# A change to a kernel

A Trainium2 kernel in Tile. Each change is traced through the code before it is run; then its result is given, and at the end why.

## The inputs

From the reference program:

~~~python
kernel_name = 'mk_prb_d1_jaxref_r4_309c20'
def setup_inputs(seed: int=0):
    np.random.seed(seed)
    _w = jnp.asarray
    def _L0_attn_setup():
        import jax, jax.numpy as jnp
        import numpy as np
        B, T, C = (8, 256, 512)
        def wkv(time_decay, time_first, k, v):
            w = -jnp.exp(time_decay)
            u = time_first
            b, t, c = k.shape
            k_t = jnp.transpose(k, (1, 0, 2))
            v_t = jnp.transpose(v, (1, 0, 2))
            def step(carry, kv):
                p, q, o = carry
                kt, vt = kv
                no = jnp.maximum(o, u + kt)
                A = jnp.exp(o - no)
                Bc = jnp.exp(u + kt - no)
                y = (A * p + Bc * vt) / (A * q + Bc)
                no2 = jnp.maximum(w + o, kt)
                A2 = jnp.exp(w + o - no2)
                B2 = jnp.exp(kt - no2)
                return ((A2 * p + B2 * vt, A2 * q + B2, no2), y)
            init = (jnp.zeros((b, c), k.dtype), jnp.zeros((b, c), k.dtype), jnp.full((b, c), -1e+38, k.dtype))
            _, y = jax.lax.scan(step, init, (k_t, v_t))
            return jnp.transpose(y, (1, 0, 2))
        key = jax.random.key(seed)
        k1, k2, k3, k4, k5 = jax.random.split(key, 5)
        x = jax.random.normal(k1, (B, T, C), dtype=jnp.float32)
        W_rvk = jax.random.normal(k2, (3 * C, C), dtype=jnp.float32) / np.sqrt(C).astype(np.float32)
        W_out = jax.random.normal(k3, (C, C), dtype=jnp.float32) / np.sqrt(C).astype(np.float32)
        time_decay = jax.random.normal(k4, (C,), dtype=jnp.float32) * 0.1
        time_first = jax.random.normal(k5, (C,), dtype=jnp.float32) * 0.1
        return {'x': x, 'W_rvk': W_rvk, 'W_out': W_out, 'time_decay': time_decay, 'time_first': time_first}
    _L0_attn_in = _L0_attn_setup()
    def _L0_ffn_setup():
        import jax, jax.numpy as jnp
        import numpy as np
        B, S, H = (2, 512, 512)
        INTER = 256
        N_ROUTED = 8
        ZERO = 4
        TOTAL = N_ROUTED + ZERO
        TOP_K = 2
        SCALE = 1.5
        key = jax.random.key(seed)
        k0, k1, k2, k3, k4, k5 = jax.random.split(key, 6)
        w = 0.02
        return {'hidden_states': jax.random.normal(k0, (B, S, H), jnp.float32), 'classifier_w': jax.random.normal(k1, (TOTAL, H), jnp.float32) * w, 'e_score_correction_bias': jax.random.normal(k2, (TOTAL,), jnp.float32) * w, 'gate_w': jax.random.normal(k3, (N_ROUTED, INTER, H), jnp.float32) * w, 'up_w': jax.random.normal(k4, (N_ROUTED, INTER, H), jnp.float32) * w, 'down_w': jax.random.normal(k5, (N_ROUTED, H, INTER), jnp.float32) * w}
    _L0_ffn_in = _L0_ffn_setup()
    _d = {'L0_attn_x': _L0_attn_in['x'], 'L0_attn_W_rvk': _L0_attn_in['W_rvk'], 'L0_attn_W_out': _L0_attn_in['W_out'], 'L0_attn_time_decay': _L0_attn_in['time_decay'], 'L0_attn_time_first': _L0_attn_in['time_first'], 'L0_ffn_classifier_w': _L0_ffn_in['classifier_w'], 'L0_ffn_e_score_correction_bias': _L0_ffn_in['e_score_correction_bias'], 'L0_ffn_gate_w': _L0_ffn_in['gate_w'], 'L0_ffn_up_w': _L0_ffn_in['up_w'], 'L0_ffn_down_w': _L0_ffn_in['down_w']}
    _x0 = _d['L0_attn_x']
    _d['L0_attn_x'] = jax.random.normal(jax.random.fold_in(jax.random.key(seed), 1), (1, 2048, 512), dtype=_x0.dtype)
    del _x0
    return _d
~~~

## The kernel

This version passes the check below. Parts that the changes do not touch are left out, as marked.

~~~python
from contextlib import ExitStack
import numpy as np
import concourse.bass as bass
import concourse.tile as tile
from concourse import mybir
from concourse._compat import with_exitstack
from concourse.masks import make_identity, make_upper_triangular
F32 = mybir.dt.float32
BF16 = mybir.dt.bfloat16
I32 = mybir.dt.int32
U16 = mybir.dt.uint16
AF = mybir.ActivationFunctionType
ALU = mybir.AluOpType
AX = mybir.AxisListType
SP = mybir.EngineType.SP
P = 128
T = 2048
C = 512
CC = C // P
TB = 512
NTB = T // TB
NJ = TB // P
NT = T // P
E = 8
ET = 12
INTER = 256
IC = INTER // P
SCALE = 1.5
EPS = 1e-5
LOW = -3.0e38
O_INIT = -1.0e38
MIXED = 2
GROUP = 32
TILES = 23
MIXED_AT = (3, 7)
MAX_TILES = 40
FAR = 8192.0
NV = 5
HALF = TB // 2
QW = 32
@with_exitstack
def layer(ctx: ExitStack, tc: tile.TileContext, x, w_rvk, w_out, decay, first, cls, ebias, gu, down, out):
    nc = tc.nc
    def pool(name, bufs, **kw):
        return ctx.enter_context(tc.tile_pool(name=name, bufs=bufs, **kw))
    const = pool("const", 1)
    keep = pool("keep", 1)
    xyp = pool("xy", 5)
    ewp = pool("ew", 3)
    gathered = pool("gathered", 3)
    rows = pool("rows", 3)
    basep = pool("base", 3)
    small = pool("small", 2)
    kvp = pool("kv", 5)
    erp = pool("er", 6)
    sump = pool("sums", 1)
    five = pool("five", 2)
    dram = pool("dram", 1, space=bass.MemoryType.DRAM)
    psum = dict(space=bass.MemoryType.PSUM)
    ps_o = pool("ps_o", 2, **psum)
    early = ExitStack()
    ps_mm, ps_gu, ps_tr = (
        early.enter_context(tc.tile_pool(name=name, bufs=2, **psum)) for name in ("ps_mm", "ps_gu", "ps_tr")
    )
    banks = {}
    def change_banks():
        early.close()
        for name, n in (("gu", 1), ("p2", 1), ("p1", 2), ("p3", 1), ("pr", 1)):
            banks[name] = pool(f"ps_{name}", n, **psum)
    def bank(name, label, shape=(TB,)):
        return banks[name].tile([P, *shape], F32, tag=name, name=label)
    routing = ExitStack()
    rp = routing.enter_context(tc.tile_pool(name="route", bufs=1))
    xs = dram.tile([T, C], F32, tag="xs", name="xs")
    xt = {}
    def load_x(b):
        if b < 3:
            t = ewp.tile([P, NJ, C], F32, tag="gw", name=f"x{b}")
        else:
            t = xyp.tile([P, NJ, C], F32, tag="xy", name=f"x{b}")
        for j in range(NJ):
            i = b * NJ + j
            nc.sync.dma_start(t[:, j, :], x[i * P : (i + 1) * P, :])
            xt[i] = t[:, j, :]
    wrvk_sb = {}
    def load_w(n):
        wrvk_sb[n] = keep.tile([P, CC, C], F32, tag=f"wrvk{n}", name=f"wrvk{n}")
        nc.sync.dma_start(wrvk_sb[n], w_rvk[n])
    load_x(0)
    load_w(0)
    cls_sb = const.tile([P, CC, QW], F32, tag="cls", name="cls_sb")
    nc.sync.dma_start(cls_sb, cls)
    load_x(1)
    load_x(2)
    load_x(3)
    load_w(2)
    load_w(1)
    bias_sb = const.tile([P, ET], F32, tag="bias", name="bias_sb")
    nc.sync.dma_start(bias_sb, ebias.partition_broadcast(P))
    wdec = const.tile([P, CC], F32, tag="wdec", name="wdec")
    nc.sync.dma_start(wdec, decay)
    first_sb = const.tile([P, CC], F32, tag="first", name="first_sb")
    nc.sync.dma_start(first_sb, first)
    wout_sb = keep.tile([P, CC, C], F32, tag="wout", name="wout_sb")
    nc.sync.dma_start(wout_sb, w_out)
    def store_xn(b):
        for j in range(NJ):
            i = b * NJ + j
            nc.sync.dma_start(xs[i * P : (i + 1) * P, :], xt[i])
    ones = const.tile([P, P], BF16, tag="ones", name="ones")
    nc.vector.memset(ones, 1.0)
    blank = basep.tile([P, C], F32, tag="base", name="blank")
    nc.gpsimd.memset(blank, 0.0)
    def begin_output():
        nc.gpsimd.tensor_copy(spare[:, 1:2], mx[:, 0:1])
        for b in range(NTB):
            bs = slice(b * TB, (b + 1) * TB)
            nc.gpsimd.dma_start(out[bs, :], x[bs, :])
        nc.gpsimd.dma_start(out[T:, :], blank)
    ident = const.tile([P, P], F32, tag="ident", name="ident")
    make_identity(nc, ident)
    eps_sb = const.tile([P, 2], F32, tag="eps", name="eps_sb")
    nc.gpsimd.memset(eps_sb[:, 0:1], EPS)
    halves = const.tile([P, 2, ET], F32, tag="halves", name="halves")
    by_half = ident.rearrange("p (t c e) -> p t c e", t=2, c=2)
    nc.gpsimd.tensor_add(halves, by_half[:, :, 0, :ET], by_half[:, :, 1, :ET])
    before = const.tile([P, P], BF16, tag="before", name="before")
    make_upper_triangular(nc, before, 1.0, diag=False)
    rank = const.tile([P, ET], F32, tag="rank", name="rank")
    for n in range(ET):
        nc.gpsimd.memset(rank[:, n : n + 1], float(ET - n))
    def iota(shape, pattern, cm, tag, dt, base=0):
        i32 = rp.tile([P, *shape], I32, tag=f"{tag}_i", name=f"{tag}_i")
        nc.gpsimd.iota(i32, pattern=pattern, base=base, channel_multiplier=cm)
        t = const.tile([P, *shape], dt, tag=tag, name=tag)
        nc.gpsimd.tensor_copy(t, i32)
        return t
# ... lines 138 to 145 left out
    vals = rp.tile([P, 2, NT // 2, NV, 2], BF16, tag="vals", name="vals")
# ... lines 147 to 150 left out
    one8 = rp.tile([P, E], F32, tag="one8", name="one8")
    nc.gpsimd.memset(one8, 1.0)
    hotb = rp.tile([P, NT + 1, E], BF16, tag="hotb", name="hotb")
    nc.gpsimd.memset(hotb[:, NT, :], 0.0)
    state = []
    for c in range(CC):
        s = const.tile([P, 5], F32, tag=f"state{c}", name=f"state{c}")
# ... lines 158 to 161 left out
    mv = const.tile([P, NT, 2], F32, tag="mv", name="mv")
    rstd = const.tile([P, NT], F32, tag="rstd", name="rstd")
    shift = const.tile([P, NT], F32, tag="shift", name="shift")
    xnT = {}
    pl = ps_o.tile([P, NT, ET], F32, tag="o", name="pl")
    def norm(b, js=range(NJ)):
        n = len(js)
        at = slice(b * NJ + js[0], b * NJ + js[0] + n)
        tag = f"{b}_{js[0]}"
        for j in js:
            i = b * NJ + j
            st = small.tile([P, 6], F32, tag="st", name=f"st{i}")
# ... lines 174 to 176 left out
        ve = small.tile([P, n], F32, tag="ve", name=f"ve{tag}")
        nc.vector.tensor_scalar_add(ve, var, EPS)
        sd = small.tile([P, n], F32, tag="sd", name=f"sd{tag}")
        nc.scalar.activation(sd, var, AF.Sqrt, bias=eps_sb[:, 0:1])
        r0 = small.tile([P, n], F32, tag="r0", name=f"r0{tag}")
        nc.vector.reciprocal(r0, sd)
        sq = small.tile([P, n], F32, tag="sq", name=f"sq{tag}")
# ... lines 184 to 197 left out
    def turn_block(b, js=range(NJ)):
        if js[0] == 0:
            xnT[b] = xyp.tile([P, CC, TB], F32, tag="xy", name=f"xnT{b}")
        cols = slice(js[0] * P, (js[-1] + 1) * P)
        for c in range(CC):
            if c % 2 == 0:
                pt = ps_tr.tile([P, TB], F32, tag="tr", name=f"pt{b}_{c}_{js[0]}")
            else:
                pt = ps_gu.tile([P, TB], F32, tag="gu", name=f"pt{b}_{c}_{js[0]}")
            for j in js:
                nc.tensor.transpose(pt[:, j * P : (j + 1) * P], xt[b * NJ + j][:, c * P : (c + 1) * P], ident)
            nc.scalar.copy(xnT[b][:, c, cols], pt[:, cols])
    first_r = {}
    def half_r(c, h):
        if h == 0:
            first_r[c] = ps_mm.tile([P, TB], F32, tag="mm", name=f"pr0_{c}")
# ... lines 214 to 223 left out
        if h == 1:
            kvr[0, c, "r"] = erp.tile([P, TB], F32, tag="r", name=f"r0_{c}")
            nc.scalar.copy(kvr[0, c, "r"], first_r[c])
    lgs = {}
    def logits(b):
        lg = ps_tr.tile([P, HALF], F32, tag="tr", name=f"lg{b}")
# ... lines 230 to 240 left out
        lgs[b] = rows.tile([P, HALF], F32, tag="rb", name=f"lgs{b}")
        nc.scalar.copy(lgs[b], lg)
    def add_halves(b):
        block = pl[:, b * NJ : (b + 1) * NJ, :].rearrange("p (t j) e -> p t j e", t=2)
        for j in range(2):
            nc.tensor.matmul(
                block[:, :, j, :], lgs[b][:, j * P : (j + 1) * P], halves, start=True, stop=True
            )
    yT, kvr = {}, {}
    def project_r(b, c):
        n = f"{b}_{c}"
        ps = ps_mm.tile([P, TB], F32, tag="mm", name=f"pr{n}")
        for k in range(CC):
            nc.tensor.matmul(
                ps,
                wrvk_sb[0][:, k, c * P : (c + 1) * P],
                xnT[b][:, k, :],
                start=(k == 0),
                stop=(k == CC - 1),
            )
            if k < CC - 1:
                yield
        kvr[b, c, "r"] = erp.tile([P, TB], F32, tag="r", name=f"r{n}")
        nc.scalar.copy(kvr[b, c, "r"], ps)
        yield
    def scan(b, c):
        n = f"{b}_{c}"
        s = state[c]
        w, cf = wdec[:, c : c + 1], cfac[:, c : c + 1]
        k = kvr[b, c, "k"]
        if c == 0:
            yT[b] = xyp.tile([P, CC, TB], F32, tag="xy", name=f"yT{b}")
        obv = wk1.tile([P, 3, TB + 1], F32, tag="obv", name=f"obv{n}")
        nc.vector.tensor_copy(obv[:, :, 0:1], s[:, 0:3].unsqueeze(2))
        o, bs, bvs = (obv[:, m, 0:TB] for m in range(3))
        o2, b2, bv = (obv[:, m, 1 : TB + 1] for m in range(3))
        nc.vector.tensor_tensor_scan(o2, w.to_broadcast([P, TB]), k, s[:, 0:1], ALU.add, ALU.max)
        a2 = wk1.tile([P, TB], F32, tag="a2", name=f"a2{n}")
        nc.vector.scalar_tensor_tensor(a2, o, w, o2, ALU.add, ALU.subtract)
        nc.vector.tensor_sub(b2, k, o2)
        yield
        nc.scalar.activation(a2, a2, AF.Exp)
        nc.scalar.activation(b2, b2, AF.Exp)
        yield
        v = kvr[b, c, "v"]
        sums = wk1.tile([P, 2, TB], F32, tag="sums", name=f"sums{n}")
        sq, sp = sums[:, 0, :], sums[:, 1, :]
        nc.vector.tensor_tensor_scan(sq, bs, a2, s[:, 3:4], ALU.add, ALU.mult)
        nc.vector.tensor_mul(bv, b2, v)
        nc.vector.tensor_tensor_scan(sp, bvs, a2, s[:, 4:5], ALU.add, ALU.mult)
        er = kvr[b, c, "r"]
        nc.scalar.activation(er, er, AF.Exp, scale=-1.0)
        num = yT[b][:, c, :]
        if b + 1 < NTB:
            nc.vector.tensor_copy(s[:, 0:3].unsqueeze(2), obv[:, :, TB : TB + 1])
            nc.vector.tensor_copy(s[:, 3:5].unsqueeze(2), sums[:, :, TB - 1 : TB])
        nc.vector.scalar_tensor_tensor(sq, b2, cf, sq, ALU.mult, ALU.add)
        nc.vector.scalar_tensor_tensor(er, er, 1.0, sq, ALU.add, ALU.mult)
        nc.vector.scalar_tensor_tensor(num, bv, cf, sp, ALU.mult, ALU.add)
        yield
        def divide(h):
            hs = slice(h * HALF, (h + 1) * HALF)
            nc.vector.reciprocal(er[:, hs], er[:, hs])
            if h == 1:
                nc.vector.tensor_mul(num, num, er)
        for h in range(2):
            divisions.append(lambda h=h: divide(h))
            if (b, c) in units[-3:]:
                divide_some(len(divisions))
                yield
    divisions = []
    def divide_some(n):
        for _ in range(min(n, len(divisions))):
            divisions.pop(0)()
    wsum = {}
    left, owed = {}, []
    def weights(m, k):
        return wrvk_sb[m][:, 2 * k : 2 * k + 2, :]
    def sum_weights():
        for n in (2, 3, 4):
            wsum[n] = sump.tile([P, 2, C], F32, tag=f"T{n}", name=f"T{n}")
        nc.vector.tensor_sub(wsum[3], weights(1, 1), weights(1, 0))
        nc.vector.tensor_add(wsum[2], wsum[3], weights(2, 0))
        nc.vector.tensor_sub(wsum[4], weights(2, 1), wsum[2])
    def sum_first_weights():
        wsum[1] = weights(1, 0)
        nc.vector.tensor_sub(wsum[1], weights(1, 0), weights(2, 0))
    rsum = {}
    def r_weights(k, n):
        both = wrvk_sb[0][:, 2 * k : 2 * k + 2, :].rearrange("p k (q w n) -> p k q w n", q=2, w=2)
        return both[:, :, :, 1 - n, :]
    def sum_r_weights(first):
        def new(n):
            t = sump.tile([P, TB], F32, tag=f"R{n}", name=f"R{n}")
            rsum[n] = t.rearrange("p (k q n) -> p k q n", k=2, q=2)
        if first:
            new(3)
            rsum[1] = r_weights(0, 1)
            nc.vector.tensor_sub(rsum[3], r_weights(1, 1), r_weights(0, 1))
            nc.vector.tensor_sub(rsum[1], r_weights(0, 1), r_weights(0, 0))
        else:
            new(2)
            new(4)
            nc.vector.tensor_add(rsum[2], rsum[3], r_weights(0, 0))
            nc.vector.tensor_sub(rsum[4], r_weights(1, 0), rsum[2])
    def part(b, k, t):
        return xnT[b][:, 2 * k : 2 * k + 2, t * HALF : (t + 1) * HALF]
    def sum_tokens(b, n):
        S = {}
        if b in left:
            S = left[b]
        left[b] = S
        S[n] = sump.tile([P, 2, HALF], F32, tag=f"S{n}", name=f"S{n}_{b}")
        if n == 1:
            nc.vector.tensor_add(S[1], part(b, 0, 1), part(b, 1, 1))
        elif n == 2:
            nc.vector.tensor_sub(S[2], S[1], part(b, 0, 0))
        elif n == 3:
            nc.vector.tensor_sub(S[3], part(b, 0, 0), part(b, 0, 1))
        else:
            nc.vector.tensor_sub(S[4], part(b, 1, 0), S[2])
    def factors(b, n):
        return {
            1: lambda: (part(b, 0, 0), weights(2, 0)),
            2: lambda: (part(b, 1, 0), weights(2, 1)),
            3: lambda: (left[b][4], weights(1, 1)),
            4: lambda: (part(b, 1, 1), wsum[4]),
            5: lambda: (left[b][1], wsum[1]),
            6: lambda: (left[b][2], wsum[2]),
            7: lambda: (left[b][3], wsum[3]),
        }[n]()
    def r_factors(b, n):
        w = {
            1: lambda: r_weights(0, 0),
            2: lambda: r_weights(1, 0),
            3: lambda: r_weights(1, 1),
            4: lambda: rsum[4],
            5: lambda: rsum[1],
            6: lambda: rsum[2],
            7: lambda: rsum[3],
        }[n]()
        return factors(b, n)[0], w
    def sevens(b, c, with_r):
        n = f"{b}_{c}"
        t, ps = {}, {}
        def place(pool_, name, c_, role):
            t[role] = kvr[b, c_, name] = pool_.tile([P, TB], F32, tag=name, name=f"{name}{b}_{c_}")
            return t[role]
        def at(m):
            which = {2: "p2", 3: "p3", 5: "p3"}.get(m, "p1")
            if with_r and which != "p2":
                ps.setdefault("pr", None)
                if ps["pr"] is None:
                    ps["pr"] = bank("pr", f"pr{n}")
                h = which == "p3"
                return ps["pr"][:, h * HALF : (h + 1) * HALF]
            if m in (1, 2, 5) and not banks:
                pool_, tag = {"p1": (ps_mm, "mm"), "p2": (ps_gu, "gu"), "p3": (ps_tr, "tr")}[which]
                ps[which] = pool_.tile([P, TB], F32, tag=tag, name=f"{which}_{n}")
            elif m in (1, 2, 5):
                ps[which] = bank(which, f"{which}{'r' if with_r else ''}_{n}")
            return ps[which][:, :HALF]
        def multiply(m):
            dst = at(m)
            if with_r:
                a, w = r_factors(b, m)
                rows_ = lambda k: w[:, k, c // 2, :]
            else:
                a, w = factors(b, m)
                rows_ = lambda k: w[:, k, c * P : (c + 1) * P]
            first = m in (1, 2) or (m == 5 and not with_r)
            for k in range(2):
                nc.tensor.matmul(
                    dst,
                    rows_(k),
                    a[:, k, :],
                    start=(first and k == 0),
                    stop=(k == 1),
                    skip_group_check=True,
                )
            return dst
        def next_sums(*ns):
            if c == CC - 1 and 0 < b < NTB - 1:
                for m in ns:
                    owe(lambda m=m: sum_tokens(b + 1, m))
        pool_, k_at, v_at = (erp, ("r", c + 1), ("r", c)) if with_r else (kvp, ("k", c), ("v", c))
        def m1():
            src = multiply(1)
            nc.scalar.copy(place(pool_, *k_at, "k")[:, :HALF], src)
        def m6():
            src = multiply(6)
            nc.scalar.copy(place(pool_, *v_at, "v")[:, :HALF], src)
        def m5():
            src = multiply(5)
            if (b, c) in ((0, 2), (0, 3)):
                t["more"] = sump.tile([P, TB], F32, tag=f"R{2 * c - 2}", name=f"more{n}")
            else:
                t["more"] = five.tile([P, TB], F32, tag="more", name=f"more{'r' if with_r else ''}{n}")
            nc.scalar.copy(t["more"][:, HALF:], src)
        def m2():
            src = multiply(2)
            owe(lambda: nc.vector.tensor_add(t["k"][:, :HALF], t["k"][:, :HALF], src))
        def m7():
            src = multiply(7)
            nc.scalar.copy(t["v"][:, HALF:], src)
        def m4():
            src = multiply(4)
            nc.scalar.copy(t["k"][:, HALF:], src)
        def m3():
            src = multiply(3)
            nc.scalar.copy(t["more"][:, :HALF], src)
            owe(lambda: nc.vector.tensor_add(t["v"], t["v"], t["more"]))
        return {1: m1, 2: m2, 3: m3, 4: m4, 5: m5, 6: m6, 7: m7}, next_sums
    def first_pair(c, order):
        A, _ = sevens(0, c, False)
        B, _ = sevens(0, c + 1, False)
        for name in order.split():
            {"A": A, "B": B}[name[0]][int(name[1])]()
            yield
    def pair(b, c):
        A, _ = sevens(b, c, False)
        B, next_sums = sevens(b, c + 1, False)
        R, _ = sevens(b, c, True)
        order = "A1 A5 R1 A6 A2 R5 A7 A3 R6 A4 B1 R2 B5 B6 R7 B3 B7 R3 B2 B4 R4".split()
        done = set()
        for name in order:
            while owed and owed[0][0] <= clock[0]:
                owed.pop(0)[1]()
            {"A": A, "B": B, "R": R}[name[0]][int(name[1])]()
            done.add(name)
            for m, users in ((1, "B5 R5"), (2, "B6 R6"), (3, "B7 R7"), (4, "B3 R3")):
                if name in users and set(users.split()) <= done:
                    next_sums(m)
            clock[0] += 1
            yield
    clock = [0]
    def owe(work):
        owed.append((clock[0] + 2, work))
    def emit_owed(force=False):
        while owed and (force or not head):
            owed.pop(0)[1]()
    head = True
    units = [(b, c) for b in range(NTB) for c in range(CC)]
    def whole(gen):
        for _ in gen:
            pass
    def all_products():
        for c in (2, 3):
            yield from project_r(0, c)
        yield from first_pair(0, "A1 B1 A2 A6 B6 B2 A7 B7 A5 B5 A4 B4 A3 B3")
        yield from first_pair(2, "A1 B1 A5 A6 B6 B5 A7 B7 A3 A4 B4 B3 A2 B2")
        change_banks()
        for b in range(1, NTB):
            for c in range(0, CC, 2):
                yield from pair(b, c)
        emit_owed()
    products = all_products()
    def fill(n):
        for _ in range(n):
            next(products, None)
    def emit(n, at=0):
        for _ in range(n):
            owed.pop(at)[1]()
    manual = ExitStack()
    manual.enter_context(tc.manual_schedule())
    warm = ps_mm.tile([P, TB], F32, tag="mm", name="warm")
    for _ in range(20):
        nc.tensor.matmul(
            warm, ones, ones.unsqueeze(1).to_broadcast([P, TB // P, P]), start=True, stop=True
        )
    early_js, late_js = range(NJ // 2), range(NJ // 2, NJ)
    norm(0, early_js)
    turn_block(0, early_js)
    norm(0, late_js)
    half_r(0, 0)
    half_r(1, 0)
    turn_block(0, late_js)
    for b in range(NTB):
        if b + 1 < NTB:
            norm(b + 1)
        else:
            sum_weights()
            for n in range(1, 5):
                sum_tokens(0, n)
        if b == 0:
            half_r(0, 1)
        else:
            fill(1)
        logits(b)
        if b == 0:
            half_r(1, 1)
        fill(1)
        if b + 1 < NTB:
            turn_block(b + 1)
        add_halves(b)
    def wide(tag, n=1):
        shape = [P, NT, ET] if n == 1 else [P, n, NT, ET]
        return rp.tile(shape, F32, tag=tag, name=tag)
    def narrow(tag):
        return rp.tile([P, NT], F32, tag=tag, name=tag)
    def per_expert(a):
        return a.unsqueeze(2).to_broadcast([P, NT, ET])
    def per_tile(a, n=ET):
        return a.unsqueeze(1).to_broadcast([P, NT, n])
# ... lines 545 to 549 left out
    nc.scalar.activation(wdec, wdec, AF.Exp)
    begin_output()
    sm = narrow("sm")
    nc.vector.tensor_reduce(sm, probs, AX.X, ALU.add)
    nc.vector.reciprocal(sm, sm)
    nc.vector.tensor_tensor(probs, probs, per_expert(sm), ALU.mult)
    biased = wide("biased")
    nc.vector.tensor_tensor(biased, probs, per_tile(bias_sb), ALU.add)
    hot = wide("hot", 2)
    def best(n):
        top = narrow("top")
        nc.vector.tensor_reduce(top, biased, AX.X, ALU.max)
        h = hot[:, n]
        nc.vector.tensor_tensor(h, biased, per_expert(top), ALU.is_equal)
        nc.vector.tensor_tensor(h, h, per_tile(rank), ALU.mult)
        at = narrow("at")
        nc.vector.tensor_reduce(at, h, AX.X, ALU.max)
        nc.vector.tensor_tensor(h, h, per_expert(at), ALU.is_equal)
    best(0)
    nc.vector.scalar_tensor_tensor(biased, hot[:, 0], LOW, biased, ALU.mult, ALU.add)
    best(1)
    nc.vector.tensor_add(hotb[:, :NT, :], hot[:, 0, :, :E], hot[:, 1, :, :E])
    fill(9)
    pc = ps_o.tile([P, NT + 1, E], F32, tag="o", name="pc")
    nc.tensor.matmul(
        pc, ones, hotb[:, NT, :].unsqueeze(1).to_broadcast([P, NT + 1, E]), start=True, stop=False
    )
    for j in range(NT):
        nc.tensor.matmul(
            pc[:, j + 1 :, :],
            ones,
            hotb[:, j, :].unsqueeze(1).to_broadcast([P, NT - j, E]),
            start=False,
            stop=False,
        )
    nc.tensor.matmul(pc, before, hotb, start=False, stop=True)
    hot8 = rp.tile([P, 2, NT, E], F32, tag="hot8", name="hot8")
    nc.vector.tensor_copy(hot8, hot[:, :, :, :E])
    real = rp.tile([P, 2, NT], F32, tag="real", name="real")
    nc.vector.tensor_reduce(real, hot8, AX.X, ALU.add)
    far = rp.tile([P, 2, NT], F32, tag="far", name="far")
    nc.vector.tensor_scalar(far, real, -FAR, FAR, ALU.mult, ALU.add)
    nc.vector.tensor_tensor(hot, hot, probs.unsqueeze(1).to_broadcast([P, 2, NT, ET]), ALU.mult)
    wts = rp.tile([P, 2, NT], F32, tag="wts", name="wts")
    nc.vector.tensor_reduce(wts, hot[:, :, :, :E], AX.X, ALU.add)
    nc.vector.tensor_scalar_mul(wts, wts, 0.5 * SCALE)
    pairs = wts.rearrange("p m (j a) -> p m j a", a=2)
    for n in range(3):
        nc.vector.tensor_copy(vals[:, :, :, 2 + n, :], pairs)
        if n < 2:
            nc.vector.tensor_sub(pairs, pairs, vals[:, :, :, 2 + n, :])
    def narrow8(tag, dt=F32):
        return rp.tile([P, E], dt, tag=tag, name=tag)
    sum_first_weights()
    up_i = narrow8("up_i", I32)
    nc.vector.tensor_scalar(up_i, pc[:, NT, :], GROUP - 1.0, 0.0, ALU.add, ALU.max)
    split_i = const.tile([P, 2, E], I32, tag="split_i", name="split_i")
    nc.vector.tensor_single_scalar(split_i[:, 0, :], up_i, 2 * T - P, ALU.bitwise_and)
    nc.vector.tensor_single_scalar(split_i[:, 1, :], up_i, P - GROUP, ALU.bitwise_and)
    split = rp.tile([P, 2, E], F32, tag="split", name="split")
    nc.vector.tensor_copy(split, split_i)
    whole_places, rest_places = split[:, 0, :], split[:, 1, :]
    single = narrow8("single")
    nc.vector.tensor_single_scalar(single, rest_places, float(GROUP), ALU.is_equal)
    turns = const.tile([P, 2, E], F32, tag="turns", name="turns")
    taken = const.tile([P, 2, E], F32, tag="taken", name="taken")
    nc.vector.tensor_tensor_scan(turns[:, 1, :], one8, single, 0.0, ALU.mult, ALU.add)
    nc.vector.scalar_tensor_tensor(taken[:, 1, :], turns[:, 1, :], float(MIXED), single, ALU.is_le, ALU.mult)
    cand = narrow8("cand")
    nc.vector.scalar_tensor_tensor(cand, rest_places, 0.0, taken[:, 1, :], ALU.is_gt, ALU.subtract)
    nc.vector.tensor_tensor_scan(turns[:, 0, :], one8, cand, 0.0, ALU.mult, ALU.add)
    nc.vector.scalar_tensor_tensor(taken[:, 0, :], turns[:, 0, :], float(MIXED), cand, ALU.is_le, ALU.mult)
    need = narrow8("need")
    nc.vector.tensor_sub(need, cand, taken[:, 0, :])
    nc.vector.scalar_tensor_tensor(need, need, float(P), whole_places, ALU.mult, ALU.add)
    ends = narrow8("ends")
    nc.vector.tensor_tensor_scan(ends, one8, need, float(MIXED * P), ALU.mult, ALU.add)
    base = narrow8("base")
    nc.vector.tensor_sub(base, ends, need)
    pos = rp.tile([P, NT, E], F32, tag="pos", name="pos")
    nc.vector.tensor_tensor(pos, pc[:, :NT, :], per_tile(base, E), ALU.add)
    there = rp.tile([P, 2, E], F32, tag="there", name="there")
    nc.vector.scalar_tensor_tensor(there[:, 0, :], turns[:, 0, :], -1.0, taken[:, 0, :], ALU.add, ALU.mult)
    nc.vector.scalar_tensor_tensor(
        there[:, 1, :], turns[:, 1, :], -GROUP / P, taken[:, 1, :], ALU.add, ALU.mult
# ... lines 635 to 638 left out
    here = narrow8("here")
    nc.vector.tensor_add(here, whole_places, base)
    nc.vector.tensor_mul(here, here, mixed)
    nc.vector.scalar_tensor_tensor(here, there[:, 0, :], float(P), here, ALU.mult, ALU.subtract)
    moved = rp.tile([P, NT, E], F32, tag="moved", name="moved")
# ... lines 644 to 646 left out
    picked = rp.tile([P, 2, NT, E], F32, tag="picked", name="picked")
# ... lines 648 to 650 left out
    slot = rp.tile([P, 2, NT], F32, tag="slot", name="slot")
    nc.vector.tensor_reduce(slot, picked, AX.X, ALU.add)
    slot_i = const.tile([P, 2, NT], I32, tag="slot_i", name="slot_i")
    nc.vector.tensor_copy(slot_i, slot)
    low_i = rp.tile([P, 2, NT], I32, tag="low_i", name="low_i")
    nc.vector.tensor_single_scalar(low_i, slot_i, P - 1, ALU.bitwise_and)
    low = rp.tile([P, 2, NT], BF16, tag="low", name="low")
    nc.vector.tensor_copy(low, low_i)
    high_b = rp.tile([P, 2, NT], BF16, tag="high_b", name="high_b")
    nc.vector.tensor_sub(far, far, low)
    nc.vector.tensor_add(high_b, far, slot)
    def place_tiles():
        later = rp.tile([P, MAX_TILES, E - 1], F32, tag="later", name="later")
        nc.vector.tensor_tensor(
            later,
            tiles_f.unsqueeze(2).to_broadcast([P, MAX_TILES, E - 1]),
            ends[:, : E - 1].unsqueeze(1).to_broadcast([P, MAX_TILES, E - 1]),
            ALU.is_ge,
        )
        which = rp.tile([P, MAX_TILES + 1], F32, tag="which", name="which")
        nc.vector.tensor_reduce(which[:, :MAX_TILES], later, AX.X, ALU.add)
        nc.vector.tensor_scalar_mul(which[:, MAX_TILES:], ends[:, E - 1 :], 1.0 / P)
        which_i = const.tile([P, MAX_TILES + 1], I32, tag="which_i", name="which_i")
        nc.vector.tensor_copy(which_i, which)
        return which_i
    NK = 2 * NT
    pi = ps_o.tile([P, NV, MAX_TILES], F32, tag="o", name="pi")
    fill(16)
    H = NT // 2
    def in_pairs(a, m):
        return a[:, m].rearrange("p (j a) -> p j a", a=2)
    tok0 = ewp.tile([P, H, NV, MAX_TILES, 2], BF16, tag="gw", name="tok0")
    tok1 = ewp.tile([P, H, NV, MAX_TILES, 2], BF16, tag="gw", name="tok1")
    lowhot = ewp.tile([P, NK // 2, P, 2], BF16, tag="gw", name="lowhot")
    for m, tok in enumerate((tok0, tok1)):
        ks = slice(m * H, (m + 1) * H)
        nc.vector.tensor_tensor(
            lowhot[:, ks],
            lane.unsqueeze(1).to_broadcast([P, H, P, 2]),
            in_pairs(low, m).unsqueeze(2).to_broadcast([P, H, P, 2]),
            ALU.is_equal,
        )
        hh = rp.tile([P, H, MAX_TILES, 2], BF16, tag="hh", name=f"hh{m}")
        nc.vector.tensor_tensor(
            hh,
            tiles128.unsqueeze(1).to_broadcast([P, H, MAX_TILES, 2]),
            in_pairs(high_b, m).unsqueeze(2).to_broadcast([P, H, MAX_TILES, 2]),
            ALU.is_equal,
        )
        nc.vector.tensor_tensor(
            tok,
            hh.unsqueeze(2).to_broadcast([P, H, NV, MAX_TILES, 2]),
            vals[:, m].unsqueeze(3).to_broadcast([P, H, NV, MAX_TILES, 2]),
            ALU.mult,
        )
        for j in range(NT):
            k = m * NT + j
            nc.tensor.matmul(
                pi,
                lowhot[:, k // 2, :, k % 2],
                tok[:, j // 2, :, :, j % 2],
                start=(k == 0),
                stop=(k == NK - 1),
            )
        if m == 0:
            fill(2)
    which_i = place_tiles()
    emit(2)
    nc.vector.tensor_scalar_mul(wdec, wdec, -1.0)
    cfac = const.tile([P, CC], F32, tag="cfac", name="cfac")
    nc.vector.tensor_add(cfac, first_sb, wdec)
    nc.scalar.activation(cfac, cfac, AF.Exp)
    zero = rp.tile([P, 2, NT], F32, tag="zero", name="zero")
    nc.vector.tensor_reduce(zero, hot[:, :, :, E:], AX.X, ALU.add)
    zw = const.tile([P, NT], F32, tag="zw", name="zw")
    nc.vector.tensor_add(zw, zero[:, 0], zero[:, 1])
    nc.vector.tensor_scalar_mul(zw, zw, SCALE)
    pis = rp.tile([P, NV, MAX_TILES], F32, tag="pis", name="pis")
    nc.vector.tensor_copy(pis, pi)
    token = const.tile([P, MAX_TILES], F32, tag="token", name="token")
    nc.vector.scalar_tensor_tensor(token, pis[:, 0], float(P), pis[:, 1], ALU.mult, ALU.add)
    token_i = const.tile([P, MAX_TILES], I32, tag="token_i", name="token_i")
    nc.vector.tensor_scalar(token_i, token, -float(P), 0.0, ALU.add, ALU.max)
    empty = const.tile([P, MAX_TILES], F32, tag="empty", name="empty")
    nc.vector.tensor_scalar(empty, token, float(P), spare[:, 0:1], ALU.is_lt, ALU.mult)
    to_i = const.tile([P, MAX_TILES], I32, tag="to_i", name="to_i")
    nc.vector.scalar_tensor_tensor(to_i, token, -float(P), empty, ALU.add, ALU.add)
    wplace = const.tile([P, MAX_TILES], F32, tag="wplace", name="wplace")
    nc.vector.tensor_add(wplace, pis[:, 3], pis[:, 4])
    nc.vector.tensor_add(wplace, wplace, pis[:, 2])
    def mixed_tiles():
        nonlocal late_i, owner_i
        late = const.tile([P, 1 + MIXED], F32, tag="late", name="late")
        nc.vector.tensor_single_scalar(late[:, 0:1], tok_p, float(P - GROUP), ALU.is_ge)
        nc.vector.tensor_add(late[:, 1:], token[:, :MIXED], empty[:, :MIXED])
        nc.vector.tensor_scalar(late[:, 1:], late[:, 1:], spare[:, 0:1], late[:, 0:1], ALU.subtract, ALU.mult)
        late_i = const.tile([P, MIXED], I32, tag="late_i", name="late_i")
        nc.vector.tensor_scalar(late_i, late[:, 1:], spare[:, 0:1], -float(P), ALU.add, ALU.add)
        turn8 = const.tile([P, 2, E], F32, tag="turn8", name="turn8")
        nc.vector.tensor_mul(turn8, turns, taken)
        owns = const.tile([P, MIXED, 2, E], F32, tag="owns", name="owns")
        nc.vector.tensor_tensor(
            owns,
            turn8.unsqueeze(1).to_broadcast([P, MIXED, 2, E]),
            number.unsqueeze(2).unsqueeze(3).to_broadcast([P, MIXED, 2, E]),
            ALU.is_equal,
        )
        nc.vector.tensor_tensor(
            owns, owns, expert.unsqueeze(1).unsqueeze(2).to_broadcast([P, MIXED, 2, E]), ALU.mult
        )
        owner = const.tile([P, MIXED, 2], F32, tag="owner", name="owner")
        nc.vector.tensor_reduce(owner, owns, AX.X, ALU.add)
        owner_i = const.tile([P, MIXED, 2], I32, tag="owner_i", name="owner_i")
        nc.vector.tensor_copy(owner_i, owner)
    late_i = owner_i = None
    st = {}
    seq = list(range(MIXED, TILES))
    for m, at in enumerate(MIXED_AT):
        seq.insert(at, m)
    def column(i):
        return seq[i] if i < TILES else 0
    def is_mixed(i):
        return i < TILES and seq[i] < MIXED
    parts = [(i, h) for i in range(TILES) for h in range(1 + is_mixed(i))]
    ahead = [sum(p[0] < i for p in parts) for i in range(TILES + 1)]
    def gather(i, token=token_i):
        xg = gathered.tile([P, C], F32, tag="xg", name=f"xg{i}")
        nc.gpsimd.indirect_dma_start(
            out=xg,
            out_offset=None,
            in_=xs,
            in_offset=bass.IndirectOffsetOnAxis(ap=token[:, column(i) : column(i) + 1], axis=0),
        )
        st.setdefault(i, {"w": [], "e": [], "d": []})["xg"] = xg
    def fetch(i, h=0, which=None):
# ... lines 786 to 795 left out
        w = ewp.tile([P, CC, 2 * INTER], F32, tag="gw", name=f"gw{i}_{h}")
        nc.sync.dma_start(w, gu[bass.ds(e, 1)].rearrange("o p c n -> p (o c) n"))
        s = st.setdefault(i, {"w": [], "e": [], "d": []})
        s["w"].append(w)
        s["e"].append(e)
    def fetch_down(i, h=0):
        d = ewp.tile([P, IC, C], F32, tag="dw", name=f"dw{i}_{h}")
        nc.sync.dma_start(d, down[bass.ds(st[i]["e"][h], 1)].rearrange("o p c n -> p (o c) n"))
        st[i]["d"].append(d)
    fetched = {"w": 0, "d": 0}
    def fetch_parts(what, i):
        while fetched[what] < min(ahead[i] + 3, len(parts)):
            (fetch if what == "w" else fetch_down)(*parts[fetched[what]])
            fetched[what] += 1
    def product(i, out_, lhs, rhs, c, last):
        if not is_mixed(i):
            nc.tensor.matmul(out_, lhs[:, c, :], rhs[0][:, c, :], start=(c == 0), stop=(c == last))
            return
# ... lines 814 to 823 left out
    def turn(i):
        pt = bank("gu", f"px{i}", (CC, P))
        for c in range(CC):
            nc.tensor.transpose(pt[:, c, :], st[i]["xg"][:, c * P : (c + 1) * P], ident)
        xgT = wk1.tile([P, CC, P], F32, tag="xgT", name=f"xgT{i}")
        nc.scalar.copy(xgT, pt)
        st[i]["xgT"] = xgT
    def flip(i):
        xp = wk1.tile([P, 2, C], U16, tag="xp", name=f"xp{i}")
        nc.scalar.copy(xp, st[i]["xg"].bitcast(U16).rearrange("p (c h) -> p h c", h=2))
        xq = ex_p.tile([P, 2 * CC, P], U16, tag="xq", name=f"xq{i}")
        nc.sync.dma_start_transpose(xq, xp.rearrange("p h c -> p (h c)"))
        st[i]["xq"] = xq
    def unite(i):
        xgT = wk1.tile([P, CC, P], F32, tag="xgT", name=f"xgT{i}")
        nc.scalar.copy(
            xgT.bitcast(U16).rearrange("p c (t h) -> p c t h", h=2),
            st[i]["xq"].rearrange("p (h c) t -> p c t h", h=2),
        )
        st[i]["xgT"] = xgT
    def up(i, cs):
        if 0 in cs:
            st[i]["pg"] = bank("gu", f"pg{i}", (2, INTER))
        pg = st[i]["pg"]
        xgT, w = st[i]["xgT"], st[i]["w"]
# ... lines 849 to 861 left out
    def activate(i):
        pg = st[i]["pg"]
        act = ex_p.tile([P, INTER], F32, tag="act", name=f"act{i}")
        nc.scalar.activation(act, pg[:, 0, :], AF.Tanh, scale=0.5)
        nc.vector.scalar_tensor_tensor(act, act, 1.0, pg[:, 0, :], ALU.add, ALU.mult)
        nc.vector.tensor_mul(act, act, pg[:, 1, :])
        st[i]["act"] = act
        if not is_mixed(i):
            st[i]["actT"] = act.rearrange("p (c t) -> p c t", c=IC)
    def turn_act(i):
        pt = ps_o.tile([P, IC, P], F32, tag="o", name=f"pa{i}")
        for c in range(IC):
            nc.tensor.transpose(pt[:, c, :], st[i]["act"][:, c * P : (c + 1) * P], ident)
        actT = wk1.tile([P, IC, P], F32, tag="actT", name=f"actT{i}")
        nc.scalar.copy(actT, pt)
        st[i]["actT"] = actT
    def finish(i, weight=wplace, to=to_i):
        po = ps_o.tile([P, C], F32, tag="o", name=f"po{i}")
        for c in range(IC):
            product(i, po, st[i]["actT"], st[i]["d"], c, IC - 1)
        yo = rows.tile([P, C], F32, tag="rb", name=f"yo{i}")
        nc.scalar.activation(yo, po, AF.Identity, scale=weight[:, column(i) : column(i) + 1])
        k = column(i)
        def scatter(ps, index):
            nc.gpsimd.indirect_dma_start(
                out=out,
                out_offset=bass.IndirectOffsetOnAxis(ap=index, axis=0),
                in_=yo[ps],
                in_offset=None,
                compute_op=ALU.add,
            )
# ... lines 893 to 898 left out
    held = []
    def scatter_held():
        while held:
            held.pop()()
    def first_half(i, n):
        fetch_parts("w", i)
        up(i, (0, 1))
        if i > 0 and is_mixed(i - 1):
            turn_act(i - 1)
        up(i, (2, 3))
        divide_some(2)
        activate(i)
        if i + 4 < n:
            gather(i + 4)
        scatter_held()
    def second_half(i, n):
        if i + 1 < n:
            unite(i + 1)
        if i + 2 < n:
            flip(i + 2)
        if i > 0:
            finish(i - 1)
        fetch_parts("d", i)
    xrows, orows, added = {}, {}, []
    def read_xn(b, js=range(NJ)):
        if b >= NTB - 2:
            t = ewp.tile([P, NJ, C], F32, tag="gw", name=f"xrows{b}")
        for j in js:
            i = b * NJ + j
            if b >= NTB - 2:
                xrows[i] = t[:, j, :]
            else:
                xrows[i] = basep.tile([P, C], F32, tag="base", name=f"xrow{i}")
            nc.sync.dma_start(xrows[i], xs[i * P : (i + 1) * P, :])
    def read_out(b):
        t = xyp.tile([P, NJ, C], F32, tag="xy", name=f"orows{b}")
        for j in range(NJ):
            i = b * NJ + j
            orows[i] = t[:, j, :]
            nc.sync.dma_start(orows[i], out[i * P : (i + 1) * P, :])
            nc.vector.scalar_tensor_tensor(
                orows[i], xrows[i], zw[:, i : i + 1], orows[i], ALU.mult, ALU.add
            )
    def accumulate():
        for n in added:
            nc.gpsimd.dma_start(out[n * P : (n + 1) * P, :], xrows[n], accum_op=ALU.add)
        added.clear()
    def attention(b, js=range(NJ)):
        divide_some(len(divisions))
        for j in js:
            i = b * NJ + j
            if i >= (NTB - 2) * NJ - 2 and (j >= 2 if i in orows else j % 2 == 1):
                po = bank("p1", f"pw{i}")
            else:
                po = ps_o.tile([P, C], F32, tag="o", name=f"pw{i}")
            if i == NT - 1:
                for h, ph in enumerate((po, bank("p3", "pw_last"))):
                    hs = slice(h * C // 2, (h + 1) * C // 2)
                    for c in range(CC):
                        nc.tensor.matmul(
                            ph[:, : C // 2],
                            yT[b][:, c, j * P : (j + 1) * P],
                            wout_sb[:, c, hs],
                            start=(c == 0),
                            stop=(c == CC - 1),
                        )
                        yield
                    nc.vector.tensor_add(orows[i][:, hs], orows[i][:, hs], ph[:, : C // 2])
                    nc.sync.dma_start(out[i * P : (i + 1) * P, hs], orows[i][:, hs])
                continue
            for c in range(CC):
                nc.tensor.matmul(
                    po,
                    yT[b][:, c, j * P : (j + 1) * P],
                    wout_sb[:, c, :],
                    start=(c == 0),
                    stop=(c == CC - 1),
                )
                yield
            if i in orows:
                nc.vector.tensor_add(orows[i], orows[i], po)
                nc.sync.dma_start(out[i * P : (i + 1) * P, :], orows[i])
            else:
                nc.vector.scalar_tensor_tensor(
                    xrows[i], xrows[i], zw[:, i : i + 1], po, ALU.mult, ALU.add
                )
                added.append(i)
                if j % 2 == 1 and i < (NTB - 2) * NJ - 2:
                    accumulate()
    routing.close()
    wk1 = pool("wk1", 1)
    ex_p = pool("exp", 2)
    gather(0)
    gather(1)
    which_late = const.tile([P, 1], I32, tag="which_late", name="which_late")
    nc.gpsimd.tensor_copy(which_late[0:1, :], which_i[0:1, column(1) : column(1) + 1])
    gather(2)
    fetch(0)
    fetch(1, 0, which_late[0:1, 0:1])
    for i in range(2):
        fetch_down(i)
        fetched["w"] += 1
        fetched["d"] += 1
    fill(3)
    sum_tokens(1, 1)
    emit(1)
    sum_tokens(1, 2)
    emit(1)
    sum_r_weights(True)
    sum_tokens(1, 3)
    emit(2)
    sum_tokens(1, 4)
    sum_r_weights(False)
    emit(2)
    mixed_tiles()
    head = False
    fill(9)
    turn(0)
    flip(1)
    stages = [scan(*u) for u in units]
    DONE = 7 + 9 + 16 + 2 + 12
    STEPS = 2 * CC + 7 * CC + 21 * (len(units) - CC) // 2
    UNIT = 16.5
    after = {10: (0, 0), 12: (0, 1), 16: (0, 2), 18: (0, 3), 26: (1, 0), 28: (1, 1), 35: (1, 2), 36: (1, 3)}
    groups = -(-(STEPS - DONE) // CC) + len(after)
    total = groups * 3.43 + TILES * 5.2
    table = []
    def plan(at, what, *args):
        table.append((at, iter([(what, *args)]) if callable(what) else what))
    for at in (-1, 3, 5, 10, 11.5):
        plan(at, stages[0])
    for u in range(1, len(units)):
        for at in (0, 5, 7.5, 12, 14):
            plan((u - 1) * UNIT + 10.5 + at, stages[u])
    plan(3, gather, 3)
    one = total / groups / CC
    for m in range(groups):
        if m in after:
            b, j = after[m]
            group = attention(b, [j])
            plan(CC * m * one - 16, read_xn, b, [j])
            plan(CC * (m + 1) * one + 1, group)
        else:
            group = products
        for k in range(CC):
            plan((CC * m + k) * one, group)
    last = max(set(range(groups)) - set(after))
    plan(CC * (last + 1) * one + 1, products)
    spread = (total - 12) / TILES
    for i in range(TILES):
        plan(4 + spread * i, first_half, i, TILES)
        plan(4 + spread * (i + 0.6), second_half, i, TILES)
    plan(6 + spread * (TILES - 1), read_xn, NTB - 2)
    plan(7 + spread * TILES, read_xn, NTB - 1)
    plan(3 + spread * TILES, finish, TILES - 1)
    for _, work in sorted(table, key=lambda entry: entry[0]):
        todo = next(work, None)
        if todo:
            todo[0](*todo[1:])
    whole(attention(NTB - 2))
    manual.close()
    count = nc.values_load(
        which_i[0:1, MAX_TILES : MAX_TILES + 1],
        min_val=0,
        max_val=MAX_TILES,
        skip_runtime_bounds_check_because="a sum of E counts of at most 16, with 4096 places in all",
    )
    with tc.If(count > TILES):
        with tc.For_i(TILES, MAX_TILES, 1) as i:
            cols = {}
            for name, a, dt in (
                ("which", which_i, I32), ("token", token_i, I32), ("to", to_i, I32), ("weight", wplace, F32)
            ):
                cols[name] = small.tile([P, 1], dt, tag=f"col_{name}", name=f"col_{name}")
                nc.vector.tensor_copy(cols[name], a[:, bass.ds(i, 1)])
            gather(TILES, cols["token"])
            fetch(TILES, 0, cols["which"][0:1, 0:1])
            fetch_down(TILES)
# ... lines 1077 to 1086 left out
):
    import concourse.bacc as bacc
    from concourse.bass_utils import run_bass_kernel_spmd
    def arr(a):
        return np.asarray(a)
    def rows(w):
        return arr(w).reshape(-1, CC, P).transpose(2, 1, 0)
    gate = arr(L0_ffn_gate_w).reshape(E, INTER, CC, P).transpose(0, 3, 2, 1)
    up = arr(L0_ffn_up_w).reshape(E, INTER, CC, P).transpose(0, 3, 2, 1)
    laid = {
# ... lines 1097 to 1102 left out
        "ebias": arr(L0_ffn_e_score_correction_bias),
        "gu": np.concatenate([gate, up], axis=3),
        "down": arr(L0_ffn_down_w).reshape(E, C, IC, P).transpose(0, 3, 2, 1),
    }
    nc = bacc.Bacc("TRN2", target_bir_lowering=False, num_devices=1, dynamic_dma_scratch_size=4096)
    arrays, args = {}, []
    for name, a in laid.items():
        a = np.ascontiguousarray(a)
        arrays[f"in_{name}_dram"] = a
        args.append(
            nc.dram_tensor(f"in_{name}_dram", a.shape, mybir.dt.from_np(a.dtype), kind="ExternalInput").ap()
        )
    args.append(nc.dram_tensor("out_0_dram", (T + P, C), F32, kind="ExternalOutput").ap())
# ... lines 1116 to 1120 left out
~~~

## The check

Each version is built for the chip and then run in the instruction-level simulator with its race detector on. The run must end, and the outputs must be finite and agree with the reference within bounds. A version can fail by a data race, a semaphore race, a deadlock, NaN or inf, wrong values, a read of memory that it has not written, or a refusal by the build. The simulator fills memory that was never written with NaN and refuses most reads of bytes that still belong to an earlier tile. Tile gives a tile its slot at its first write; tiles of one tag take their slots in the order in which the code first writes them, while other ready work may be reordered; a deadlock over slots is found when the kernel is built. The race detector takes semaphore waits and drains, with what follows from them, as order. Queue order serves between TensorE's matmuls and transposes, except in the row-tile case below; on another engine it does not order a compute instruction's write after an earlier compute instruction's read, whatever the distance. It also counts as data races, when nothing orders them, two engines on one PSUM bank and 32-partition quadrant, reads included; two matmuls from different row tiles of one tiling mode into one bank and quadrant; and two Pool instructions in which different Q7 cores both read or both write the same 16 partitions, the cores being counted from each operand's start partition. A wait on an engine's compute instruction covers its earlier compute instructions. Most reads of SBUF or PSUM bytes last written under another tensor's name are refused, padding included.

## Change 1, to the kernel above

~~~diff
--- before.py
+++ after.py
@@ -65,7 +65,7 @@
     banks = {}
     def change_banks():
         early.close()
-        for name, n in (("gu", 1), ("p2", 1), ("p1", 2), ("p3", 1), ("pr", 1)):
+        for name, n in (("p1", 2), ("pr", 1), ("p2", 1), ("p3", 1), ("gu", 1)):
             banks[name] = pool(f"ps_{name}", n, **psum)
     def bank(name, label, shape=(TB,)):
         return banks[name].tile([P, *shape], F32, tag=name, name=label)
@@ -433,7 +433,7 @@
         def m5():
             src = multiply(5)
             if (b, c) in ((0, 2), (0, 3)):
-                t["more"] = sump.tile([P, TB], F32, tag=f"R{2 * c - 2}", name=f"more{n}")
+                t["more"] = basep.tile([P, TB], F32, tag="base", name=f"more{n}")
             else:
                 t["more"] = five.tile([P, TB], F32, tag="more", name=f"more{'r' if with_r else ''}{n}")
             nc.scalar.copy(t["more"][:, HALF:], src)
@@ -451,20 +451,22 @@
             nc.scalar.copy(t["more"][:, :HALF], src)
             owe(lambda: nc.vector.tensor_add(t["v"], t["v"], t["more"]))
         return {1: m1, 2: m2, 3: m3, 4: m4, 5: m5, 6: m6, 7: m7}, next_sums
-    def first_pair(c, order):
-        A, _ = sevens(0, c, False)
-        B, _ = sevens(0, c + 1, False)
+    def first_four():
+        steps = {name: sevens(0, c, False)[0] for c, name in enumerate("ABCD")}
+        order = "A1 B1 A2 A6 B6 B2 A7 B7 A4 B4 C2 C1 D1 A5 D2 B5 C6 D6 A3 C7 B3 D7 C5 D5 C4 D4 C3 D3"
         for name in order.split():
-            {"A": A, "B": B}[name[0]][int(name[1])]()
+            steps[name[0]][int(name[1])]()
             yield
     def pair(b, c):
         A, _ = sevens(b, c, False)
         B, next_sums = sevens(b, c + 1, False)
         R, _ = sevens(b, c, True)
         order = "A1 A5 R1 A6 A2 R5 A7 A3 R6 A4 B1 R2 B5 B6 R7 B3 B7 R3 B2 B4 R4".split()
+        if (b, c) == (1, 0):
+            order = "A1 R1 B1 A2 A5 A6 B6 A3 A7 B7 B5 A4 B2 R6 B4 R5 R7 B3 R2 R3 R4".split()
         done = set()
         for name in order:
-            while owed and owed[0][0] <= clock[0]:
+            while not head and owed and owed[0][0] <= clock[0]:
                 owed.pop(0)[1]()
             {"A": A, "B": B, "R": R}[name[0]][int(name[1])]()
             done.add(name)
@@ -487,8 +489,7 @@
     def all_products():
         for c in (2, 3):
             yield from project_r(0, c)
-        yield from first_pair(0, "A1 B1 A2 A6 B6 B2 A7 B7 A5 B5 A4 B4 A3 B3")
-        yield from first_pair(2, "A1 B1 A5 A6 B6 B5 A7 B7 A3 A4 B4 B3 A2 B2")
+        yield from first_four()
         change_banks()
         for b in range(1, NTB):
             for c in range(0, CC, 2):
@@ -589,6 +590,7 @@
     nc.vector.tensor_reduce(real, hot8, AX.X, ALU.add)
     far = rp.tile([P, 2, NT], F32, tag="far", name="far")
     nc.vector.tensor_scalar(far, real, -FAR, FAR, ALU.mult, ALU.add)
+    emit(2)
     nc.vector.tensor_tensor(hot, hot, probs.unsqueeze(1).to_broadcast([P, 2, NT, ET]), ALU.mult)
     wts = rp.tile([P, 2, NT], F32, tag="wts", name="wts")
     nc.vector.tensor_reduce(wts, hot[:, :, :, :E], AX.X, ALU.add)
@@ -715,7 +717,7 @@
         if m == 0:
             fill(2)
     which_i = place_tiles()
-    emit(2)
+    emit(4)
     nc.vector.tensor_scalar_mul(wdec, wdec, -1.0)
     cfac = const.tile([P, CC], F32, tag="cfac", name="cfac")
     nc.vector.tensor_add(cfac, first_sb, wdec)
@@ -999,20 +1001,15 @@
         fetch_down(i)
         fetched["w"] += 1
         fetched["d"] += 1
-    fill(3)
-    sum_tokens(1, 1)
-    emit(1)
-    sum_tokens(1, 2)
-    emit(1)
+    fill(6)
+    for n in range(1, 5):
+        sum_tokens(1, n)
+    emit(2)
     sum_r_weights(True)
-    sum_tokens(1, 3)
-    emit(2)
-    sum_tokens(1, 4)
     sum_r_weights(False)
-    emit(2)
     mixed_tiles()
     head = False
-    fill(9)
+    fill(6)
     turn(0)
     flip(1)
     stages = [scan(*u) for u in units]
~~~

### Trace

1. The hunks in order.
- H1: `change_banks` opens the same five PSUM pools (6 banks) in another order.
- H2: `more0_2` and `more0_3` move from `sump` tags R2/R4 to `basep` tag "base" (3 slots, [P,512] F32, like `blank`).
- H3: `first_four` interleaves units A..D (c=0..3) over tags "mm" (p1), "gu" (p2), "tr" (p3), each with 2 slots. It also touches `kvp` "k"/"v" (5 slots) and `five` "more" (2 slots). Pair (1,0) gets a new order, and the `owed` drain is gated by `not head`.
- H4: `all_products` calls `first_four`.
- H5: `emit(2)` is added after `far`.
- H6: `emit(2)` becomes `emit(4)`.
- H7: the head tail becomes `fill(6)`, four `sum_tokens(1,n)`, `emit(2)`, both `sum_r_weights`, then `fill(6)`.

2. Position of each product step. The opening loop fills 1+2+2+2 = 7 steps, which agrees with the 7 in `DONE`. The two `project_r` calls yield 4 each, steps 1..8.
- `fill(9)` covers steps 8..16: the last of `project_r`, then A1 B1 A2 A6 B6 B2 A7 B7.
- `fill(16)` covers 17..32: A4 B4 C2 C1 D1 A5 D2 B5 C6 D6 A3 C7 B3 D7 C5 D5.
- `fill(2)` is C4 D4.
- The first `fill(6)` is C3 D3, `change_banks`, then A1 R1 B1 A2 of pair (1,0).
- The second `fill(6)` is A5 A6 B6 A3 A7 B7.
The total is 7+9+16+2+12 = 46, equal to `DONE`.

3. Do the `emit` counts match the queue? After `fill(9)` the queue holds A2 and B2, and H5's `emit(2)` pops both. `fill(16)` adds C2, D2, A3, B3 in that order, and `emit(4)` pops exactly these. The first `fill(6)` adds C3, D3 and pair A2; `emit(2)` pops C3 and D3. No pop meets an empty list.

4. Does C2 before C1 break the closure? `t["k"]` is looked up only when the lambda runs, at `emit(4)`, after C1 has placed it. The first matmul of each has `start=True` into its own tile. Per unit, p1 keeps the order 1, 6, 7, 4 and p3 keeps 5 then 3, so the accumulation is unchanged.

5. Do the early PSUM slots cycle?
- "gu": A2 and B2 fill both slots; C2 needs A2's add, which is now emitted before `fill(16)`. D2 needs B2's add, emitted at the same place.
- "mm": C1 follows A4 and its copy, D1 follows B4.
- "tr": C5 follows A3's copy, D5 follows B3's.
- `wsum[1]`: `sum_first_weights()` precedes `fill(16)`, where A5 first appears. It overwrites `weights(1,0)` and leaves `weights(2,0)` for C1 and D1.
All releases are earlier in program order.

6. Tag "base". `blank` takes slot 1, `more0_2` slot 2 and `more0_3` slot 3. Each `more` is written in both halves (m5 writes `[:, HALF:]`, m3 writes `[:, :HALF]`) before its add at the last `emit(2)`. Later `xrow` tiles wait on those adds, which are long emitted. In `five`, `more0_0` and `more0_1` are freed at `emit(4)`, before pair A5.

7. Does any product read `left[1]` before `sum_tokens(1,n)` exists? A1 R1 B1 A2 use `factors(b,1)` or `(b,2)`, which read only `xnT[1]` and raw weights. R1 reads `r_weights(0,0)`, the `1 - n = 1` half; `rsum[1]` overwrites in place `r_weights(0,1)`, the other half. The S tags have one slot; the last readers of block 0 (C3, D3 for S4) precede the new writes. R2/R4 in `sump` now have no earlier occupant. This place holds.

8. Are the `kvp` and `erp` slots enough? Tag "k" has 5 slots. k0_0..k0_3 hold four, and pair A1 takes the fifth for k1_0. B1 now comes at pair step 3 and writes k1_1 with `nc.scalar.copy(place(pool_, *k_at, "k")[:, :HALF], src)`. That is a sixth live tile. The first release is k0_0, whose last reader is `nc.vector.tensor_sub(b2, k, o2)` in `scan(0,0)`, emitted from the table at time -1, after the whole head. In the old order the head ran pair steps 1..10, ending at A4, so B1 (step 11) came inside the table. The new order puts the copy of k1_1 on ScalarE ahead of the instruction that frees its slot.

9. Does that close into a cycle? The region is inside `tc.manual_schedule()`. The Trainium skill, "PSUM — Partial Sum Buffer", states that the ScalarE and VectorE queues are strict FIFO. ScalarE stalls at the k1_1 copy until VectorE reaches the scan's `tensor_sub`. VectorE work between the two points:
- `sum_tokens(1,n)`: needs C3/D3 matmuls, which come earlier.
- The C3/D3 adds: need ScalarE copies issued before B1.
- `sum_r_weights` and `mixed_tiles`: no later ScalarE work.
- The `owed` drain in the second `fill(6)`, with `head = False`.
Clocks: A1 0, R1 1, B1 2, A2 3 (due 5). A5 runs at clock 4. At A6 (clock 5) the A2 add is emitted; it needs the k1_0 copy, made before B1, and the p2 matmul. A6 runs at 5, B6 at 6, A3 at 7 (due 9), A7 at 8. At B7, clock 9, `owed[0][0] <= clock[0]` holds, so `nc.vector.tensor_add(t["v"], t["v"], t["more"])` for unit (1,0) is emitted inside the head. It reads v1_0 and `more1_0`, written by the ScalarE copies of A5, A6, A3 and A7, all queued behind the k1_1 copy. The cycle in program order: k1_1 copy waits for the k0_0 release, the release waits for the scan's `tensor_sub`, that sits behind the v add on VectorE, and the add waits for ScalarE copies behind the k1_1 copy.

10. Tag "v" shows the same excess. A6 takes the fifth slot and B6 writes v1_1 as a sixth. v0_0 is released by `tensor_mul(bv, b2, v)`, which needs `nc.scalar.activation(b2, b2, AF.Exp)`, emitted later on ScalarE than the v1_1 copy. This cycle needs only ScalarE to keep its order. How strictly `manual_schedule` holds program order is taken here as an assumption. The finding rests on each queue following the emitted order there, and the hand-counted `emit` calls are written for such an order.

11. Remaining places. In "r", R1 places r1_1 as the fifth of 6 slots. In bank "pr", R1's `start=True` comes before R5, and R5 has `first` false, so it overwrites cleared columns; R2 goes to p2. R1, R6, R7, R4 keep their order in the lower half. H1 changes which physical bank each pool receives, with the total at 2+6 = 8.

12. Weighing. The queue counts, the accumulation order and the early banks close. The sixth "k" tile at B1 and the sixth "v" tile at B6 are written in the head, ahead of the scan that frees their slots, and both close a cycle under emitted order. A slot deadlock is found at build, before any simulated fault. The forecast is a deadlock; a pass would need the scheduler to move the scan's work ahead of these copies.

Verdict before the run: it deadlocks (chance of passing: 12 in 100).

### Result

The version deadlocked.

~~~text
DeadlockException: Deadlock detected!
Tile xg3_1066 (needed by I-1069, InstDMACopy from kernel.py::780) is waiting for a slot of tag 'xg' of pool 'gathered' (bufs=3); all of that tag's slots are held by xg0_912, xg1_916, xg2_922.
Tile k1_1_977 (needed by I-978, InstTensorCopy from kernel.py::429) is waiting for a slot of tag 'k' of pool 'kv' (bufs=5); all of that tag's slots are held by k0_0_643, k0_1_648, k0_2_773, k0_3_778, k1_0_967.
If the tiles on a line above must be live at the same time, raise bufs= for their tag or give some of them another tag.
  line 1113, in kernel: with tile.TileContext(nc) as tc:
~~~

## Trying a fix

Steps 8 and 9 found it: `k1_1` waits for tag 'k' (bufs=5) of pool 'kv', held by `k0_0` to `k1_0`. The `xg3` line is likely a consequence. Step 10's 'v' excess is the same slip; both B1 and B6 must leave the head.

~~~diff
--- before.py
+++ after.py
@@ -464,5 +464,5 @@
         order = "A1 A5 R1 A6 A2 R5 A7 A3 R6 A4 B1 R2 B5 B6 R7 B3 B7 R3 B2 B4 R4".split()
         if (b, c) == (1, 0):
-            order = "A1 R1 B1 A2 A5 A6 B6 A3 A7 B7 B5 A4 B2 R6 B4 R5 R7 B3 R2 R3 R4".split()
+            order = "A1 R1 A2 A5 A6 R5 A7 A3 R6 A4 B1 R2 B5 B6 R7 B3 B7 R3 B2 B4 R4".split()
         done = set()
         for name in order:
@@ -1002,5 +1002,5 @@
         fetched["w"] += 1
         fetched["d"] += 1
-    fill(6)
+    fill(5)
     for n in range(1, 5):
         sum_tokens(1, n)
@@ -1010,5 +1010,5 @@
     mixed_tiles()
     head = False
-    fill(6)
+    fill(7)
     turn(0)
     flip(1)
~~~

In tags 'k' and 'v' the head now places only `k1_0` and `v1_0` of pair (1,0); B1 follows the scan's `tensor_sub` and B6 keeps its old table position. The fills still total 12. The first ends after C3 D3 A1 R1 A2, so A5 finds its token sums and `emit(2)` still pops C3 and D3. R6 takes the sixth 'r' slot, as before the change. From B1 on the order is the passing one. A hidden fault in the reordered banks or 'base' slots remains the main risk. Chance of passing: 87 in 100.

The patched version passed the check.

The run confirms that the build's deadlock is gone once B1 and B6 follow the head; it was not run on a chip. The patch cures the fault. It gives up the early places of B1, B6 and B7 and leaves three pair steps, not four, ahead of the token sums. "both B1 and B6 must leave the head" is too strong: the message also offers more `bufs`. No hunk was tested alone.

## Why change 1 failed

The rule, from the code and the message: within `tc.manual_schedule()` a tile beyond `bufs` waits at its first write for a slot, and the build deadlocks if the release depends on work emitted behind that write on the same engine. Before the change the ten pair steps of the head held no B step, so B1, the eleventh, was emitted after the first stage of `scan(0,0)`.

On a chip. The build stops while the instructions are being ordered, so no program exists and nothing reaches a chip.

The trace in hindsight. The forecast was right, by the cause reported. Step 8 decided it and holds. The doubt of step 10 about `manual_schedule` is settled this far: the scan was not moved ahead of the copy. The cycle of step 9 is likely but not printed; it took emitted order as queue order, an assumption the trace declared. The "v" excess of step 10 is not in the message and was not run alone; the patched version does not have it in the head. The trace did not foresee the `xg3` wait. Step 7 took C3 and D3 as the last readers of S4 and found no read of `left[1]` before `sum_tokens(1, n)`; both hold by the code.

To carry over. When steps of a hand-ordered schedule are moved earlier, count the live tiles of each tag at every first write against `bufs`, and check that the release of the tile to be freed does not depend, directly or through other queues, on work emitted behind that write on the same engine. A last reader emitted before the write is the simple case, but it is not required. By the table's numbers the patched version still emits B6, the sixth "v" tile, just before the `tensor_mul(bv, b2, v)` that frees `v0_0` (about 4.997 against 5). The exponentials which that product needs are emitted at 3, ahead of the copy on ScalarE, so no cycle closes.
